# Starting each expert group from inside the block period, with paced scatters and earlier reuse of idle buffers in the tail

A Trainium2 kernel in Tile, reviewed for correctness before it was run.

## The reference

~~~python
import numpy as np
import jax
import jax.numpy as jnp
def _softmax(x, axis=-1):
    return jax.nn.softmax(x, axis=axis)
def _gelu(x):
    return jax.nn.gelu(x, approximate=True)
def _silu(x):
    return jax.nn.silu(x)
def _sigmoid(x):
    return jax.nn.sigmoid(x)
def _layernorm(x, axis=-1, eps=1e-05):
    m = jnp.mean(x, axis=axis, keepdims=True)
    v = jnp.var(x, axis=axis, keepdims=True)
    return (x - m) / jnp.sqrt(v + eps)
def _scatter_add(tgt, idx, src, axis=0):
    return tgt.at[idx].add(src)
def _segment_sum(src, seg, n):
    return jax.ops.segment_sum(src, seg, n)
kernel_name = 'mk_seq_preln_d1_jaxref_r4_e4cb5b'
def setup_inputs(seed: int=0):
    np.random.seed(seed)
    _w = jnp.asarray
    def _L0_attn_setup():
        import jax, jax.numpy as jnp
        import numpy as np
        LN_EPS = 1e-05
        WKV_EPS = 1e-08
        def _layernorm(x, g, b):
            mu = jnp.mean(x, axis=-1, keepdims=True)
            var = jnp.mean((x - mu) ** 2, axis=-1, keepdims=True)
            return (x - mu) * jax.lax.rsqrt(var + LN_EPS) * g + b
        def _time_mix(xn, Wr, Ww, Wk, Wv, Wo, time_decay):
            r = jax.nn.sigmoid(jnp.einsum('bsd,ed->bse', xn, Wr))
            w = -jnp.exp(jnp.einsum('bsd,ed->bse', xn, Ww))
            k = jnp.einsum('bsd,ed->bse', xn, Wk)
            v = jnp.einsum('bsd,ed->bse', xn, Wv)
            ewk = jnp.exp(w + k)
            decay = jnp.exp(time_decay)
            def step(carry, inp):
                num, den = carry
                e, vt = inp
                num = decay * num + e * vt
                den = decay * den + e
                wkv = num / (den + WKV_EPS)
                return ((num, den), wkv)
            B, S, D = xn.shape
            init = (jnp.zeros((B, D), xn.dtype), jnp.zeros((B, D), xn.dtype))
            (num_f, den_f), wkv = jax.lax.scan(step, init, (jnp.swapaxes(ewk, 0, 1), jnp.swapaxes(v, 0, 1)))
            wkv = jnp.swapaxes(wkv, 0, 1)
            out = jnp.einsum('bsd,ed->bse', r * wkv, Wo)
            final_state = jnp.stack([num_f, den_f], axis=1)
            return (out, final_state)
        def _channel_mix(xn, Wkey, Wval, Wrec):
            k = jnp.einsum('bsd,fd->bsf', xn, Wkey)
            k = jnp.square(jax.nn.relu(k))
            v = jnp.einsum('bsf,df->bsd', k, Wval)
            r = jax.nn.sigmoid(jnp.einsum('bsd,ed->bse', xn, Wrec))
            return r * v
        def _reference_tuple_inner(x, ln1_g, ln1_b, ln2_g, ln2_b, Wr, Ww, Wk, Wv, Wo, time_decay, time_first, Wkey, Wval, Wrec):
            tm, new_state = _time_mix(_layernorm(x, ln1_g, ln1_b), Wr, Ww, Wk, Wv, Wo, time_decay)
            x = x + tm
            x = x + _channel_mix(_layernorm(x, ln2_g, ln2_b), Wkey, Wval, Wrec)
            return (x, new_state)
        key = jax.random.key(seed)
        ks = jax.random.split(key, 16)
        B, S, D, F = (4, 512, 256, 1024)
        xavier_d = float(np.sqrt(6.0 / (D + D)))
        xavier_df = float(np.sqrt(6.0 / (D + F)))
        u = lambda k, sh, s: jax.random.uniform(k, sh, jnp.float32, -s, s)
        return {'x': jax.random.normal(ks[0], (B, S, D), jnp.float32), 'ln1_g': jnp.ones((D,), jnp.float32), 'ln1_b': jnp.zeros((D,), jnp.float32), 'ln2_g': jnp.ones((D,), jnp.float32), 'ln2_b': jnp.zeros((D,), jnp.float32), 'Wr': u(ks[1], (D, D), xavier_d), 'Ww': u(ks[2], (D, D), xavier_d), 'Wk': u(ks[3], (D, D), xavier_d), 'Wv': u(ks[4], (D, D), xavier_d), 'Wo': u(ks[5], (D, D), xavier_d), 'time_decay': jax.random.uniform(ks[6], (D,), jnp.float32, -1.0, 0.0), 'time_first': jax.random.uniform(ks[7], (D,), jnp.float32, -1.0, 1.0), 'Wkey': u(ks[8], (F, D), xavier_df), 'Wval': u(ks[9], (D, F), xavier_df), 'Wrec': u(ks[10], (D, D), xavier_d)}
    _L0_attn_in = _L0_attn_setup()
    def _L0_ffn_setup():
        import jax, jax.numpy as jnp
        import numpy as np
        DMODEL = 256
        N_EXPERTS = 32
        EXPERT_SIZE = 128
        N_HEADS = 4
        WEIGHT_SCALE = 1.0
        key = jax.random.key(seed)
        k0, k1, k2, k3 = jax.random.split(key, 4)
        x = jax.random.normal(k0, (2, 512, DMODEL), dtype=jnp.float32)
        expert_sel = jax.random.normal(k1, (N_EXPERTS, DMODEL), dtype=jnp.float32) * DMODEL ** (-0.5)
        keys = jax.random.normal(k2, (N_EXPERTS, DMODEL, EXPERT_SIZE), dtype=jnp.float32) * DMODEL ** (-0.5)
        values = jax.random.normal(k3, (N_EXPERTS, EXPERT_SIZE, DMODEL), dtype=jnp.float32) * (N_EXPERTS * EXPERT_SIZE) ** (-0.5)
        return {'x': x, 'expert_sel': expert_sel, 'keys': keys, 'values': values}
    _L0_ffn_in = _L0_ffn_setup()
    _d = {'L0_attn_x': _L0_attn_in['x'], 'L0_attn_ln1_g': _L0_attn_in['ln1_g'], 'L0_attn_ln1_b': _L0_attn_in['ln1_b'], 'L0_attn_ln2_g': _L0_attn_in['ln2_g'], 'L0_attn_ln2_b': _L0_attn_in['ln2_b'], 'L0_attn_Wr': _L0_attn_in['Wr'], 'L0_attn_Ww': _L0_attn_in['Ww'], 'L0_attn_Wk': _L0_attn_in['Wk'], 'L0_attn_Wv': _L0_attn_in['Wv'], 'L0_attn_Wo': _L0_attn_in['Wo'], 'L0_attn_time_decay': _L0_attn_in['time_decay'], 'L0_attn_time_first': _L0_attn_in['time_first'], 'L0_attn_Wkey': _L0_attn_in['Wkey'], 'L0_attn_Wval': _L0_attn_in['Wval'], 'L0_attn_Wrec': _L0_attn_in['Wrec'], 'L0_ffn_expert_sel': _L0_ffn_in['expert_sel'], 'L0_ffn_keys': _L0_ffn_in['keys'], 'L0_ffn_values': _L0_ffn_in['values']}
    _x0 = _d['L0_attn_x']
    _d['L0_attn_x'] = jax.random.normal(jax.random.fold_in(jax.random.key(seed), 1), (8, 1024, 256), dtype=_x0.dtype)
    del _x0
    return _d
def reference(L0_attn_x, L0_attn_ln1_g, L0_attn_ln1_b, L0_attn_ln2_g, L0_attn_ln2_b, L0_attn_Wr, L0_attn_Ww, L0_attn_Wk, L0_attn_Wv, L0_attn_Wo, L0_attn_time_decay, L0_attn_time_first, L0_attn_Wkey, L0_attn_Wval, L0_attn_Wrec, L0_ffn_expert_sel, L0_ffn_keys, L0_ffn_values):
    def _L0_attn_ref(x, ln1_g, ln1_b, ln2_g, ln2_b, Wr, Ww, Wk, Wv, Wo, time_decay, time_first, Wkey, Wval, Wrec):
        import jax, jax.numpy as jnp
        import numpy as np
        LN_EPS = 1e-05
        WKV_EPS = 1e-08
        def _layernorm(x, g, b):
            mu = jnp.mean(x, axis=-1, keepdims=True)
            var = jnp.mean((x - mu) ** 2, axis=-1, keepdims=True)
            return (x - mu) * jax.lax.rsqrt(var + LN_EPS) * g + b
        def _time_mix(xn, Wr, Ww, Wk, Wv, Wo, time_decay):
            r = jax.nn.sigmoid(jnp.einsum('bsd,ed->bse', xn, Wr))
            w = -jnp.exp(jnp.einsum('bsd,ed->bse', xn, Ww))
            k = jnp.einsum('bsd,ed->bse', xn, Wk)
            v = jnp.einsum('bsd,ed->bse', xn, Wv)
            ewk = jnp.exp(w + k)
            decay = jnp.exp(time_decay)
            def step(carry, inp):
                num, den = carry
                e, vt = inp
                num = decay * num + e * vt
                den = decay * den + e
                wkv = num / (den + WKV_EPS)
                return ((num, den), wkv)
            B, S, D = xn.shape
            init = (jnp.zeros((B, D), xn.dtype), jnp.zeros((B, D), xn.dtype))
            (num_f, den_f), wkv = jax.lax.scan(step, init, (jnp.swapaxes(ewk, 0, 1), jnp.swapaxes(v, 0, 1)))
            wkv = jnp.swapaxes(wkv, 0, 1)
            out = jnp.einsum('bsd,ed->bse', r * wkv, Wo)
            final_state = jnp.stack([num_f, den_f], axis=1)
            return (out, final_state)
        def _channel_mix(xn, Wkey, Wval, Wrec):
            k = jnp.einsum('bsd,fd->bsf', xn, Wkey)
            k = jnp.square(jax.nn.relu(k))
            v = jnp.einsum('bsf,df->bsd', k, Wval)
            r = jax.nn.sigmoid(jnp.einsum('bsd,ed->bse', xn, Wrec))
            return r * v
        def _reference_tuple_inner(x, ln1_g, ln1_b, ln2_g, ln2_b, Wr, Ww, Wk, Wv, Wo, time_decay, time_first, Wkey, Wval, Wrec):
            tm, new_state = _time_mix(_layernorm(x, ln1_g, ln1_b), Wr, Ww, Wk, Wv, Wo, time_decay)
            x = x + tm
            x = x + _channel_mix(_layernorm(x, ln2_g, ln2_b), Wkey, Wval, Wrec)
            return (x, new_state)
        return _reference_tuple_inner(x, ln1_g, ln1_b, ln2_g, ln2_b, Wr, Ww, Wk, Wv, Wo, time_decay, time_first, Wkey, Wval, Wrec)[0]
    def _L0_ffn_ref(x, expert_sel, keys, values):
        import jax, jax.numpy as jnp
        import numpy as np
        DMODEL = 256
        N_EXPERTS = 32
        EXPERT_SIZE = 128
        N_HEADS = 4
        WEIGHT_SCALE = 1.0
        B, S, D = x.shape
        xt = x.reshape(-1, D)
        N = xt.shape[0]
        sel_logits = jnp.einsum('nd,ed->ne', xt, expert_sel)
        gates = jax.nn.sigmoid(sel_logits)
        sel_val, sel_idx = jax.lax.top_k(gates, N_HEADS)
        gate_full = jnp.zeros_like(gates).at[jnp.arange(N)[:, None], sel_idx].set(sel_val)
        scores = jax.nn.relu(jnp.einsum('nd,edf->nef', xt, keys))
        scores = scores * gate_full[:, :, None]
        out = jnp.einsum('nef,efv->nv', scores, values)
        return out.reshape(B, S, -1)
    x = L0_attn_x
    x = x + _L0_attn_ref(_layernorm(x, axis=-1), L0_attn_ln1_g, L0_attn_ln1_b, L0_attn_ln2_g, L0_attn_ln2_b, L0_attn_Wr, L0_attn_Ww, L0_attn_Wk, L0_attn_Wv, L0_attn_Wo, L0_attn_time_decay, L0_attn_time_first, L0_attn_Wkey, L0_attn_Wval, L0_attn_Wrec)
    x = x + _L0_ffn_ref(_layernorm(x, axis=-1), L0_ffn_expert_sel, L0_ffn_keys, L0_ffn_values)
    return x
_drawn_inputs = setup_inputs
def setup_inputs(seed=0):
    import zlib
    import numpy as np
    out = dict(_drawn_inputs(seed))
    spreads = {'L0_attn_ln1_g': (1.0, 0.2),
     'L0_attn_ln1_b': (0.0, 0.1),
     'L0_attn_ln2_g': (1.0, 0.2),
     'L0_attn_ln2_b': (0.0, 0.288)}
    factors = {}
    for name, (base, spread) in spreads.items():
        noise = np.random.default_rng([zlib.crc32(name.encode()), seed]).standard_normal(out[name].shape)
        drawn = base * np.exp(spread * noise) if base else spread * noise
        out[name] = jnp.asarray(drawn.astype(out[name].dtype))
    for name, factor in factors.items():
        out[name] = (out[name] * factor).astype(out[name].dtype)
    return out
~~~

## The kernel before

This version passed the check below.

Parts that the change does not touch are left out, as marked.

~~~python
from contextlib import ExitStack
import concourse.bass as bass
import concourse.tile as tile
from concourse import mybir
from concourse._compat import with_exitstack
from concourse.masks import make_identity
F32 = mybir.dt.float32
BF16 = mybir.dt.bfloat16
U32 = mybir.dt.uint32
I32 = mybir.dt.int32
AF = mybir.ActivationFunctionType
ALU = mybir.AluOpType
AX = mybir.AxisListType
PSUM = bass.MemoryType.PSUM
DRAM = bass.MemoryType.DRAM
ET = mybir.EngineType
P = 128
EPS = 1e-5
WKV_EPS = 1e-8
TOP = 4
PAD = 4
TAGS = 8
NOWHERE = float(1 << 20)
RUN = 8
TS = 256
GROUPS = ((10, 6, 2.2, 4, 0.5), (5, 4, 1.6, 4, 0.7), (1, 2, 1.0, 2, 1.0))
# ... lines 27 to 38 left out
):
    nc = tc.nc
    B, S, D = x.shape
    F = w_key.shape[-1]
    NE = w_exp.shape[1]
    KC = D // P
    FC = F // P
    TB = 512
    NT = TB // P
    NB = S // TB
    SJ = TS // P
    DX = D + TAGS
    EW = KC * P + D
    const = ctx.enter_context(tc.tile_pool(name="const", bufs=1))
    keep = ctx.enter_context(tc.tile_pool(name="keep", bufs=1))
    p1 = ctx.enter_context(tc.tile_pool(name="p1", bufs=1))
    p2 = ctx.enter_context(tc.tile_pool(name="p2", bufs=2))
    p3 = ctx.enter_context(tc.tile_pool(name="p3", bufs=3))
    p4 = ctx.enter_context(tc.tile_pool(name="p4", bufs=4))
    p16 = ctx.enter_context(tc.tile_pool(name="p16", bufs=16))
    ps_a = ctx.enter_context(tc.tile_pool(name="ps_a", bufs=4, space=PSUM))
    ps_c = ctx.enter_context(tc.tile_pool(name="ps_c", bufs=4, space=PSUM))
    dram = ctx.enter_context(tc.tile_pool(name="dram", bufs=1, space=DRAM))
    blocks = [(b, n) for b in range(B) for n in range(NB)]
    groups, first = [], 0
    for size, *_ in GROUPS:
        groups.append(list(range(first, first + size)))
        first += size
    assert first == len(blocks)
    group_of = {i: g for g, members in enumerate(groups) for i in members}
    def load(i):
        b, n = blocks[i]
        xt = p3.tile([P, NT, D], F32, tag="x", name=f"x_{i}")
# ... lines 72 to 77 left out
    ident = const.tile([P, P], F32, name="ident")
    make_identity(nc, ident)
    nhalf = const.tile([P, NT], F32, name="nhalf")
    nc.gpsimd.memset(nhalf, -0.5)
    csb = const.tile([P, 5, KC], F32, name="csb")
    nc.scalar.dma_start(out=csb, in_=cols)
    att = const.tile([P, 6, KC, D], F32, name="att")
# ... lines 85 to 87 left out
    wkey = const.tile([P, KC, F], F32, name="wkey")
    nc.sync.dma_start(out=wkey, in_=w_key.rearrange("(c p) f -> p c f", p=P))
    wval = const.tile([P, FC, D], F32, name="wval")
    nc.sync.dma_start(out=wval, in_=w_val.rearrange("(c p) d -> p c d", p=P))
    wsel = const.tile([P, KC, NE], F32, name="wsel")
    nc.scalar.dma_start(out=wsel, in_=w_sel.rearrange("(c p) e -> p c e", p=P))
    wexp = const.tile([P, NE, EW], F32, name="wexp")
# ... lines 95 to 97 left out
    W_R, W_W, W_K, W_V, W_O, W_REC = range(6)
    edec = const.tile([P, KC], F32, name="edec")
    nc.scalar.activation(edec, csb[:, 4, :], AF.Exp)
    ones = const.tile([P, P], BF16, name="ones")
    nc.gpsimd.memset(ones, 1.0)
    before = const.tile([P, P], BF16, name="before")
# ... lines 104 to 107 left out
    for g, members in enumerate(groups):
        gt = len(members) * TB
        r = const.tile([P, NE], F32, name=f"region1_{g}")
        nc.gpsimd.iota(
# ... lines 112 to 114 left out
            channel_multiplier=0,
            allow_small_or_imprecise_dtypes=True,
        )
        region1.append(r)
        n_tiles.append(gt * TOP // TS + NE // 2)
        regions.append(NE * (gt + TS))
        xs.append(dram.tile([regions[g] + TS, DX], F32, name=f"xs_{g}"))
        ys.append(dram.tile([gt * TOP, D], F32, name=f"ys_{g}"))
    tile_no = const.tile([P, 1], F32, name="tile_no")
    nc.gpsimd.iota(
        tile_no, pattern=[[0, 1]], base=0, channel_multiplier=1, allow_small_or_imprecise_dtypes=True
    )
    place = const.tile([P, NT], F32, name="place")
    nc.gpsimd.iota(
# ... lines 129 to 131 left out
        channel_multiplier=TOP,
        allow_small_or_imprecise_dtypes=True,
    )
    acc_d = [dram.tile([TB, D], F32, name=f"acc_{i}") for i in range(len(blocks))]
# ... lines 136 to 139 left out
    def clear(g):
        zeros = p2.tile([P, DX], F32, tag="g", name=f"zeros_{g}")
# ... lines 142 to 145 left out
        for j in range(SJ):
            fills.append(
                nc.sync.dma_start(
                    out=front_rows[:, j * P : (j + 1) * P, :].rearrange("e p d -> p e d"),
                    in_=zeros[:, None, :].to_broadcast([P, NE, DX]),
                )
            )
            fills.append(
                nc.sync.dma_start(
                    out=xs[g][regions[g] + j * P : regions[g] + (j + 1) * P, :], in_=zeros
                )
            )
        for fill in fills:
            apart("scatter", g, fill)
    def moments(src, i, k):
        mv = p2.tile([P, NT, 2], F32, tag="mv", name=f"mv_{i}_{k}")
        for t in range(NT):
            st = p3.tile([P, 6], F32, tag="st", name=f"st_{i}_{k}_{t}")
# ... lines 164 to 166 left out
    def rsqrt(var, i, k):
        ve = p2.tile([P, NT], F32, tag="ve", name=f"ve_{i}_{k}")
        if i < 2 and k in "abc":
            nc.gpsimd.tensor_scalar(ve, var, EPS, None, ALU.add)
            rs = p2.tile([P, NT], F32, tag=f"rs_{k}", name=f"rs_{i}_{k}")
# ... lines 172 to 174 left out
        bits = p2.tile([P, NT], I32, tag="bits", name=f"bits_{i}_{k}")
        nc.vector.tensor_scalar(bits, ve.bitcast(I32), 1, None, ALU.logical_shift_right)
        rs = p2.tile([P, NT], F32, tag=f"rs_{k}", name=f"rs_{i}_{k}")
        nc.vector.tensor_scalar(rs.bitcast(I32), bits, -1.0, float(0x5F3759DF), ALU.mult, ALU.add)
        step = p2.tile([P, NT], F32, tag="step", name=f"step_{i}_{k}")
# ... lines 180 to 192 left out
    def transposed(src, c, i, k):
        ps = ps_a.tile([P, TB], F32, tag="a", name=f"tr_{i}_{k}_{c}")
# ... lines 195 to 197 left out
    def project(w, rhs, i, k):
        ps = ps_a.tile([P, TB], F32, tag="a", name=f"pj_{i}_{k}")
# ... lines 200 to 203 left out
    routed = {}
    stores = {g: [] for g in range(len(groups))}
    def norm_a(i):
        m = mine[i]
        xa = p2.tile([P, NT, D], F32, tag="xa", name=f"xa_{i}")
        mv, rs = norm(m["x"], xa, i, "a")
        vb = p2.tile([P, NT], F32, tag="vb", name=f"vb_{i}")
# ... lines 211 to 214 left out
    def norm_b(i):
        m = mine[i]
        xn = p2.tile([P, NT, D], F32, tag="xn", name=f"xn1_{i}")
# ... lines 218 to 222 left out
    def turn_b(i):
        m = mine[i]
        xT = p3.tile([P, KC, TB], F32, tag="xT", name=f"xT1_{i}")
# ... lines 226 to 231 left out
    def mix_wk(i, c):
        m = mine[i]
        if c == 0:
            m["rw"] = p1.tile([P, KC, TB], F32, tag="rw", name=f"rw_{i}")
            m["tail"] = p2.tile([P, 2, KC], F32, tag="tail", name=f"tail_{i}")
        es = slice(c * P, (c + 1) * P)
        ps = project(lambda k: att[:, W_W, k, es], m["xT1"], i, f"w{c}")
        ek = p2.tile([P, TB], F32, tag="ek", name=f"ek_{i}_{c}")
# ... lines 240 to 244 left out
    def mix_vr(i, c):
# ... lines 246 to 248 left out
        ev = p2.tile([P, TB], F32, tag="ev", name=f"ev_{i}_{c}")
# ... lines 250 to 253 left out
    def mix_scan(i, c):
        n = blocks[i][1]
        m = mine[i]
        ek, ev, rc, tail = m["ek", c], m["ev", c], m["rw"][:, c, :], m["tail"]
        last = mine[i - 1]["tail"] if n else None
        num0 = last[:, 0, c : c + 1] if n else 0.0
        den0 = last[:, 1, c : c + 1] if n else 0.0
        decay = edec[:, c : c + 1].to_broadcast([P, TB])
        nc.vector.tensor_tensor_scan(ek, decay, ek, den0, ALU.mult, ALU.add)
# ... lines 263 to 270 left out
    def mix_out(i):
        m = mine[i]
        rw = m["rw"]
        for h in range(NT // 2):
            ps = ps_a.tile([P, 2, D], F32, tag="a", name=f"tm_{i}_{h}")
# ... lines 276 to 287 left out
    def scale_shift(src, i, k):
        mv = moments(src, i, k)
        rs = rsqrt(mv[:, :, 1], i, k)
        nb = p2.tile([P, NT], F32, tag=f"nb_{k}", name=f"nb_{i}_{k}")
# ... lines 292 to 304 left out
    def apply_c(i):
        m = mine[i]
        m["xn2"] = p2.tile([P, NT, D], F32, tag="xn", name=f"xn2_{i}")
        apply(m["xa"], m["xn2"], *m["c"])
    def turn_c(i):
        m = mine[i]
        xT = p3.tile([P, KC, TB], F32, tag="xT", name=f"xT2_{i}")
# ... lines 312 to 317 left out
    def receptance(i):
# ... lines 319 to 321 left out
        for h in range(NT // 2):
            ps = ps_a.tile([P, 2, D], F32, tag="a", name=f"rec_{i}_{h}")
# ... lines 324 to 333 left out
            sg = p2.tile([P, 2, D], F32, tag="sg", name=f"sg_{i}_{h}")
            nc.scalar.activation(sg, ps, AF.Tanh, scale=0.5)
            m["sg"].append(sg)
        m["cm"] = [ps_c.tile([P, 2, D], F32, tag="c", name=f"cm_{i}_{h}") for h in range(NT // 2)]
    def keys_of(i, f):
        m = mine[i]
        ps = project(lambda k: wkey[:, k, f * P : (f + 1) * P], m["xT2"], i, f"f{f}")
        k2 = p3.tile([P, TB], F32, tag="k2", name=f"k2_{i}_{f}")
# ... lines 342 to 344 left out
    def values_of(i, f):
        m = mine[i]
        k2 = m.pop(("k2", f))
        for t in range(NT):
            nc.tensor.matmul(
                m["cm"][t // 2][:, t % 2, :],
                k2[:, t * P : (t + 1) * P],
                wval[:, f, :],
                start=(f == 0 and t % 2 == 0),
                stop=(f == FC - 1),
                skip_group_check=True,
            )
    def channel(i, f):
# ... lines 358 to 372 left out
    def apply_d(i):
        m = mine[i]
        m["x3"] = p2.tile([P, NT, DX], F32, tag="x3", name=f"x3_{i}")
        apply(m["x"], m["x3"], *m["d"])
    def turn_d(i):
        m = mine[i]
        xT = p3.tile([P, KC, TB], F32, tag="xT", name=f"xT3_{i}")
# ... lines 380 to 382 left out
    def gates_of(i):
        m = mine[i]
        xT = m["xT3"]
        ps = ps_a.tile([P, NT, NE], F32, tag="a", name=f"lg_{i}")
# ... lines 387 to 395 left out
        el = p1.tile([P, NT, NE], F32, tag="el", name=f"el_{i}")
        nc.scalar.activation(el, ps, AF.Exp, scale=-1.0)
        nc.vector.tensor_scalar(el, el, 1.0, None, ALU.add)
        ga = p2.tile([P, NT, NE + PAD], F32, tag="ga", name=f"ga_{i}")
        nc.vector.memset(ga[:, :, NE:], -1.0)
        nc.vector.reciprocal(ga[:, :, :NE], el)
        m8 = p2.tile([P, NT, 8], F32, tag="m8", name=f"m8_{i}")
        rp = p1.tile([P, NT, NE + PAD], F32, tag="rp", name=f"rp_{i}")
# ... lines 404 to 408 left out
        chosen = p2.tile([P, NT, NE], BF16, tag="chosen", name=f"chosen_{i}")
        nc.vector.tensor_tensor(chosen, ga[:, :, :NE], rp[:, :, :NE], ALU.not_equal)
        m["ga"], m["chosen"] = ga, chosen
    def rows_of(i):
        m = mine[i]
        g = group_of[i]
        chosen = m["chosen"]
        ps = ps_a.tile([P, NT, NE], F32, tag="a", name=f"rank_{i}")
        prior = counted.get(g)
        nc.tensor.matmul(ps, before, chosen, start=True, stop=False, skip_group_check=True)
        for s in range(1, NT):
            nc.tensor.matmul(
# ... lines 421 to 423 left out
                start=False,
                stop=(s == NT - 1 and prior is None),
                skip_group_check=True,
            )
        total = p2.tile([P, NT, NE], BF16, tag="total", name=f"total_{i}")
        if prior is not None:
            nc.tensor.matmul(ps, ones, prior, start=False, stop=True, skip_group_check=True)
        key = p2.tile([P, NT, NE], F32, tag="key", name=f"key_{i}")
        nc.vector.tensor_tensor(key, ps, region1[g][:, None, :].to_broadcast([P, NT, NE]), ALU.add)
        nc.vector.tensor_tensor(key, key, chosen, ALU.mult)
        k8 = p2.tile([P, NT, 8], F32, tag="k8", name=f"k8_{i}")
        for t in range(NT):
            nc.vector.max(k8[:, t, :], key[:, t, :])
        tc.keep_in_program_order(
            nc.vector.tensor_scalar(
                m["x3"][:, :, D], place, float(groups[g].index(i) * TB * TOP), None, ALU.add
            )
        )
        nc.vector.tensor_copy(m["x3"][:, :, D + 1 :], k8[:, :, : TAGS - 1])
        row = p2.tile([P, NT, TOP], U32, tag="row", name=f"row_{i}")
        nc.vector.tensor_scalar(row, k8[:, :, :TOP], -1.0, None, ALU.add)
        chosen_sum = p2.tile([P, NE], F32, tag="csum", name=f"csum_{i}")
# ... lines 446 to 450 left out
        m["row"], m["key"], m["k8"] = row, key, k8
    waiting = []
    own_names = set()
    def scatter(i):
        waiting.extend((i, t, k) for t in range(NT) for k in range(TOP))
    def behind_others(s):
        own_names.add(s.ins.name)
        for other in reversed(nc.cur_bb.bb.instructions):
            if other.engine == ET.Pool and other.name not in own_names:
                tc.add_manual_dep(
# ... lines 461 to 465 left out
                return
    def post(count):
        for i, t, k in waiting[:count]:
            m = mine[i]
            g = group_of[i]
            s = nc.gpsimd.indirect_dma_start(
                out=xs[g],
# ... lines 473 to 475 left out
            )
            apart("scatter", g, s)
            behind_others(s)
        del waiting[:count]
    def gates_by_row(i):
        m = mine[i]
        eq = p1.tile([P, NT, NE], F32, tag="eq", name=f"eq_{i}")
        gate = keep.tile([P, NT, TOP], F32, name=f"gate_{i}")
# ... lines 484 to 490 left out
    tables = {}
    blocks_over = []
    def tile_table(g):
        T = n_tiles[g]
        H = TS // 2
        assert T <= P
        scratch = p2.tile([P, NT * D], F32, tag="xn", name=f"scratch_{g}")
        taken = [0]
        def small(shape, name, dtype=F32):
            size = 1
            for n in shape:
                size *= n
            words = size // 2 if dtype == BF16 else size
            part = scratch[:, taken[0] : taken[0] + words]
            taken[0] += words
            part = part if dtype == F32 else part.bitcast(dtype)
            return part.rearrange("p (a b) -> p a b", a=shape[0]) if len(shape) == 2 else part
        ps = ps_a.tile([P, NE], F32, tag="a", name=f"count_{g}")
        nc.tensor.matmul(ps, ones, counted[g][:, 0, :], start=True, stop=True)
        up = small([NE], "up", I32)
        nc.vector.tensor_scalar(up, ps, float(H - 1), None, ALU.add)
# ... lines 512 to 575 left out
        )
        yield
        stride = len(groups[g]) * TB + TS
        diag = small([2, P], "diag", BF16)
        ps = ps_a.tile([P, 2, P], F32, tag="a", name=f"all_{g}")
        for k in range(2):
            nc.vector.tensor_scalar(diag[:, k, :], ident, say[:, 0, k : k + 1], None, ALU.mult)
        nc.tensor.matmul(ps, ones, diag, start=True, stop=True)
        limit = p1.tile([P, 2, P], F32, tag="limit", name=f"limit_{g}")
        nc.vector.tensor_scalar(limit, ps, float(stride), float(stride + TS // 2), ALU.mult, ALU.add)
        ps = ps_a.tile([4, P], F32, tag="a", name=f"tr_say_{g}")
        nc.tensor.transpose(ps, say.rearrange("p a b -> p (a b)"), ident)
        table = keep.tile([4, P], I32, name=f"table_{g}")
        nc.vector.tensor_copy(table, ps)
        tables[g] = table, limit
    WHY = "made from counts that sum to the group's choices"
    def experts(g, pause):
        table, limit = tables[g]
        T = n_tiles[g]
        EXPERT, ROW = range(0, 4, 2)
# ... lines 596 to 598 left out
        def value(t, column, half, engine):
            start = t - t % RUN if t < whole_only else t - (t - whole_only) % RUN
            if (engine, start, column, half) not in ahead:
                stop = min(start + RUN, whole_only if t < whole_only else T)
                _, ahead[engine, start, column, half] = nc.values_load_multi_w_load_instructions(
                    table[column + half : column + half + 1, start:stop],
                    engines=[engine],
                    min_val=0,
                    max_val=most[column],
                    skip_runtime_bounds_check_because=WHY,
                )
            return ahead[engine, start, column, half][t - start]
        def parts(t):
            return [(0, 0, SJ)] if t < whole_only else [(j, j, j + 1) for j in range(SJ)]
        latest = {}
        def pinned(ins):
            before_it = latest.get(ins.ins.engine)
            if before_it is not None:
                tc.add_manual_dep(
                    ins.ins,
                    before_it,
                    mybir.DependencyInfo(mybir.DependencyClass.NoSync, mybir.DependencyReason.DATA),
                    reason="the tiles keep their order",
                )
            latest[ins.ins.engine] = ins.ins.name
            return ins
        def fetch(t):
            tag = "xT" if blocks_over and t % 2 else "xg"
            xg = p3.tile([P, SJ, DX], F32, tag=tag, name=f"xg_{g}_{t}")
            for half, j0, j1 in parts(t):
                at = value(t, ROW, half, ET.SP)
                n = j1 - j0
                source = xs[g][bass.ds(at, n * P), :].rearrange("(p j) d -> p j d", j=n)
                nc.sync.dma_start(out=xg[:, j0:j1, :], in_=source)
            return xg
        def places(t, xg):
            later = p2.tile([P, SJ, TOP], F32, tag="later", name=f"later_{g}_{t}")
            pinned(
                nc.vector.tensor_tensor(
                    later,
                    xg[:, :, D + 1 : D + 1 + TOP],
                    limit[:, :, t : t + 1].to_broadcast([P, SJ, TOP]),
                    ALU.is_gt,
                )
            )
            order = p2.tile([P, SJ], F32, tag="order", name=f"order_{g}_{t}")
            pinned(nc.vector.tensor_reduce(order, later, AX.X, ALU.add))
            to = p16.tile([P, SJ], U32, tag="to", name=f"to_{g}_{t}")
            pinned(nc.vector.tensor_tensor(to, order, xg[:, :, D], ALU.add))
            return to
        def keys(t):
            ks = []
            for half, _, _ in parts(t):
                e = value(t, EXPERT, half, ET.DVE)
                key = p4.tile([P, KC * P], F32, tag="key", name=f"key_{g}_{t}_{half}")
                pinned(nc.vector.tensor_copy(key, wexp[:, bass.ds(e, 1), : KC * P]))
                ks.append(key)
            return ks
        def turn(t, xg):
            ps = ps_a.tile([P, KC, TS], F32, tag="a", name=f"trx_{g}_{t}")
            for c in range(KC):
                for j in range(SJ):
                    last = pinned(
                        nc.tensor.transpose(
                            ps[:, c, j * P : (j + 1) * P], xg[:, j, c * P : (c + 1) * P], ident
                        )
                    )
            return ps, last
        def hidden(t, xgT, ks):
            ps = ps_a.tile([P, TS], F32, tag="a", name=f"ph_{g}_{t}")
            for key, (_, j0, j1) in zip(ks, parts(t)):
                cols = slice(j0 * P, j1 * P)
                for c in range(KC):
                    last = pinned(
                        nc.tensor.matmul(
                            ps[:, cols],
                            key[:, c * P : (c + 1) * P],
                            xgT[:, c, cols],
                            start=(c == 0),
                            stop=(c == KC - 1),
                        )
                    )
            return ps, last
        def result(t, hs):
            ps = ps_c.tile([P, SJ, D], F32, tag="c", name=f"po_{g}_{t}")
            for half, j0, j1 in parts(t):
                e = value(t, EXPERT, half, ET.PE)
                for j in range(j0, j1):
                    last = pinned(
                        nc.tensor.matmul(
                            ps[:, j, :],
                            hs[:, j * P : (j + 1) * P],
                            wexp[:, bass.ds(e, 1), KC * P :],
                            start=True,
                            stop=True,
                        )
                    )
            return ps, last
        def send(yg, to):
            for j in range(SJ):
                s = nc.gpsimd.indirect_dma_start(
                    out=ys[g],
                    out_offset=bass.IndirectOffsetOnAxis(ap=to[:, j : j + 1], axis=0),
                    in_=yg[:, j, :],
                    in_offset=None,
                    bounds_check=len(groups[g]) * TB * TOP - 1,
                    oob_is_err=False,
                )
                apart("store", g, s)
        def after(ins, pe):
            if pinned(ins) and pe is not None:
                tc.add_manual_dep(
                    ins.ins,
                    pe.ins.name,
                    mybir.DependencyInfo(mybir.DependencyClass.Sync, mybir.DependencyReason.DATA),
                    reason="one signal for three stages",
                )
        fetched, turned, made, ks, to = {}, {}, {}, {}, {}
        STAGE = 2
        coming = 0
        for step in range(T + 2 * STAGE):
            while coming < min(T, step + (5 if blocks_over else 3)):
                fetched[coming] = fetch(coming)
                coming += 1
            if step == 0:
                for _ in range(pause):
                    yield
            r, h = step - 2 * STAGE, step - STAGE
            signal = None
            if 0 <= r < T:
                po, signal = result(r, made.pop(r))
            if 0 <= h < T:
                ph, signal = hidden(h, turned.pop(h), ks.pop(h))
            if step < T:
                xg = fetched.pop(step)
                trx, signal = turn(step, xg)
            if step < T:
                xgT = turned[step] = p3.tile([P, KC, TS], F32, tag="xgT", name=f"xgT_{g}_{step}")
                move = nc.scalar.copy if g else nc.vector.tensor_copy
                after(move(xgT, trx), signal)
                to[step] = places(step, xg)
            if step < T:
                ks[step] = keys(step)
            if 0 <= h < T:
                hs = made[h] = p3.tile([P, TS], F32, tag="hs", name=f"hs_{g}_{h}")
                after(nc.scalar.activation(hs, ph, AF.Relu), signal)
            if 0 <= r < T:
                tag = "k2" if blocks_over and r % 2 else "yg"
                yg = p3.tile([P, SJ, D], F32, tag=tag, name=f"yg_{g}_{r}")
                after(nc.scalar.copy(yg, po), signal)
                send(yg, to.pop(r))
            yield
    def combine(g):
        parts = [(i, t) for i in groups[g] for t in range(NT)]
        got, sums = [], {}
        def begin(j):
            i, t = parts[j]
            if t == 0:
                sums[i] = p3.tile([P, NT, D], F32, tag="x", name=f"ac_{i}")
                nc.sync.dma_start(out=sums[i], in_=acc_d[i].rearrange("(t p) d -> p t d", p=P))
        def gather(j):
            i, t = parts[j]
            tags = ("g", "xn", "xa") if blocks_over else ("g",)
            g4 = p2.tile([P, TOP, D], F32, tag=tags[j % len(tags)], name=f"g_{i}_{t}")
            first = TOP * (groups[g].index(i) * TB + t * P)
            rows = ys[g][first : first + TOP * P, :].rearrange("(p k) d -> p k d", k=TOP)
            nc.sync.dma_start(out=g4, in_=rows)
            got.append((j, [g4[:, k, :] for k in range(TOP)]))
        def add():
            j, rows = got.pop(0)
            i, t = parts[j]
            ac = sums[i][:, t, :]
            for k, gk in enumerate(rows):
                nc.vector.scalar_tensor_tensor(
                    ac, gk, routed[i][:, t, k : k + 1], ac, ALU.mult, ALU.add
                )
            return j
        def end(j):
            i, t = parts[j]
            b, n = blocks[i]
            if i == total_blocks - 1:
                rows = out[b, n * TB + t * P : n * TB + (t + 1) * P, :]
                nc.sync.dma_start(out=rows, in_=sums[i][:, t, :])
            elif t == NT - 1:
                rows = out[b, n * TB : (n + 1) * TB, :].rearrange("(t p) d -> p t d", p=P)
                nc.sync.dma_start(out=rows, in_=sums[i])
        begin(0)
        yield
        added = []
        for j in range(len(parts)):
            if j + 1 < len(parts):
                begin(j + 1)
            gather(j)
            while len(got) > (5 if blocks_over else 1):
                added.append(add())
            while len(added) > 1:
                end(added.pop(0))
            yield
        while got or added:
            if got:
                added.append(add())
            if len(added) > 1 or not got:
                end(added.pop(0))
            yield
    total_blocks = len(blocks)
    background = []
    def advance():
        post(1)
        for entry in list(background):
            entry[1] += 1.0
            while entry[1] > 0.0:
                try:
                    entry[1] -= 1.0 / next(entry[0])
                except StopIteration:
                    background.remove(entry)
                    break
    def drain():
        while background:
            advance()
    def beside(stream):
        next(stream)
        background.append([stream, 0.0])
    def do(piece, i, *args):
        if 0 <= i < total_blocks:
            piece(i, *args)
    def period(i):
        do(norm_d, i - 1)
        if i:
            do(mix_wk, i + 1, 0)
        advance()
        do(turn_c, i)
        if i:
            do(mix_vr, i + 1, 0)
        advance()
        do(apply_d, i - 1)
        do(fetch_block, i + 2)
        do(receptance, i)
        advance()
        do(channel, i, 0)
        if i:
            do(mix_scan, i + 1, 0)
        advance()
        if i:
            do(mix_wk, i + 1, 1)
        do(turn_d, i - 1)
        do(norm_a, i + 2)
        advance()
        do(channel, i, 1)
        advance()
        if i:
            do(mix_vr, i + 1, 1)
        advance()
        do(channel, i, 2)
        do(mix_scan, i + 1, 1)
        advance()
        do(gates_of, i - 1)
        do(channel, i, 3)
        do(norm_b, i + 2)
        advance()
        do(channel, i, 4)
        advance()
        do(mix_out, i + 1)
        do(norm_c, i + 1)
        advance()
        do(channel, i, 5)
        do(rows_of, i - 1)
        do(scatter, i - 1)
        do(turn_b, i + 2)
        advance()
        do(channel, i, 6)
        advance()
        do(channel, i, 7)
        do(gates_by_row, i - 1)
        advance()
        do(apply_c, i + 1)
        do(channel_end, i)
        advance()
    STEPS = 16
    norm_a(0)
    norm_b(0)
    turn_b(0)
    mix_wk(0, 0)
    mix_vr(0, 0)
    norm_a(1)
    mix_wk(0, 1)
    mix_scan(0, 0)
    mix_vr(0, 1)
    norm_b(1)
    mix_scan(0, 1)
    turn_b(1)
    clear(0)
    mix_wk(1, 0)
    mix_vr(1, 0)
    mix_out(0)
    norm_c(0)
    mix_wk(1, 1)
    mix_vr(1, 1)
    apply_c(0)
    mix_scan(1, 0)
    done = set()
    def expert_group(g, wait, tiles, pause, sums):
        making = tile_table(g)
        next(making)
        for _ in range(wait):
            yield 1.0
        for _ in making:
            pass
        while g and ("tiles", g - 1) not in done:
            yield 1.0
        for _ in experts(g, 0 if g else 4):
            yield tiles
        done.add(("tiles", g))
        for _ in range(pause):
            yield 1.0
        while g and ("sums", g - 1) not in done:
            yield 1.0
        for _ in combine(g):
            yield sums
        done.add(("sums", g))
    for i in range(total_blocks + 1):
        for g, (size, *pace) in enumerate(GROUPS):
            if i == groups[g][-1] + 2:
                post(len(waiting))
                beside(expert_group(g, *pace))
        period(i)
        if i < 2:
            clear(i + 1)
        elif i < 6:
            load_experts(i - 2)
    blocks_over.append(True)
    post(len(waiting))
    beside(expert_group(len(groups) - 1, *GROUPS[-1][1:]))
    drain()
def kernel(
    L0_attn_x, L0_attn_ln1_g, L0_attn_ln1_b, L0_attn_ln2_g, L0_attn_ln2_b, L0_attn_Wr, L0_attn_Ww,
    L0_attn_Wk, L0_attn_Wv, L0_attn_Wo, L0_attn_time_decay, L0_attn_time_first, L0_attn_Wkey,
    L0_attn_Wval, L0_attn_Wrec, L0_ffn_expert_sel, L0_ffn_keys, L0_ffn_values,
):
    import numpy as np
    import concourse.bacc as bacc
    from concourse.bass_utils import run_bass_kernel_spmd
    a = np.asarray
    x = a(L0_attn_x)
    D = x.shape[-1]
    vectors = (L0_attn_ln1_g, L0_attn_ln1_b, L0_attn_ln2_g, L0_attn_ln2_b, L0_attn_time_decay)
    weights = (L0_attn_Wr, L0_attn_Ww, L0_attn_Wk, L0_attn_Wv, L0_attn_Wo, L0_attn_Wrec)
    keys = a(L0_ffn_keys)
    NE, _, ES = keys.shape
    given = {
        "x": x,
        "cols": np.stack([a(v) for v in vectors]).reshape(len(vectors), D // P, P).transpose(2, 0, 1),
        "w_att": np.stack([a(w).T for w in weights]),
        "w_key": a(L0_attn_Wkey).T,
        "w_val": a(L0_attn_Wval).T,
        "w_sel": a(L0_ffn_expert_sel).T,
        "w_exp": np.concatenate(
            [
                keys.reshape(NE, D // P, P, ES).transpose(2, 0, 1, 3).reshape(P, NE, -1),
                a(L0_ffn_values).transpose(1, 0, 2),
            ],
            axis=-1,
        ),
    }
    nc = bacc.Bacc("TRN2", target_bir_lowering=False, num_devices=1)
    arrays, args = {}, []
    for name, v in given.items():
        v = np.ascontiguousarray(v)
        arrays[f"in_{name}"] = v
        args.append(nc.dram_tensor(f"in_{name}", v.shape, mybir.dt.from_np(v.dtype), kind="ExternalInput").ap())
    args.append(nc.dram_tensor("out_0", x.shape, F32, kind="ExternalOutput").ap())
    with tile.TileContext(nc) as tc:
        rwkv_then_routed_experts(tc, *args)
    r = run_bass_kernel_spmd(nc, [arrays], core_ids=[0])
    return r.results[0]["out_0"]
~~~

## The change

The change starts a group's tile table and expert stream as soon as the last block of that group is routed, instead of at the next period boundary. The bulk `post(len(waiting))` is replaced by four scatters per `advance()` for a group's last block, and the expert stream yields until none of its group's scatters are waiting. For the last two periods routing moves ahead of `mix_out`. The larger prefetch and the borrowed buffers (`blocks_over`) are switched on before the final period, so the tail overlaps more work.

~~~diff
--- before.py
+++ after.py
@@ -802,9 +802,10 @@
             yield
     total_blocks = len(blocks)
     background = []
     def advance():
-        post(1)
+        last_of_group = waiting and waiting[0][0] in [members[-1] for members in groups]
+        post(4 if last_of_group else 1)
         for entry in list(background):
             entry[1] += 1.0
             while entry[1] > 0.0:
                 try:
@@ -820,8 +821,14 @@
         background.append([stream, 0.0])
     def do(piece, i, *args):
         if 0 <= i < total_blocks:
             piece(i, *args)
+    def route(i):
+        do(rows_of, i)
+        do(scatter, i)
+        for g, (_, *pace) in enumerate(GROUPS):
+            if i == groups[g][-1]:
+                beside(expert_group(g, *pace))
     def period(i):
         do(norm_d, i - 1)
         if i:
             do(mix_wk, i + 1, 0)
@@ -856,14 +863,16 @@
         do(norm_b, i + 2)
         advance()
         do(channel, i, 4)
         advance()
+        if i + 1 >= total_blocks:
+            route(i - 1)
         do(mix_out, i + 1)
         do(norm_c, i + 1)
         advance()
         do(channel, i, 5)
-        do(rows_of, i - 1)
-        do(scatter, i - 1)
+        if i + 1 < total_blocks:
+            route(i - 1)
         do(turn_b, i + 2)
         advance()
         do(channel, i, 6)
         advance()
@@ -902,8 +911,10 @@
         for _ in range(wait):
             yield 1.0
         for _ in making:
             pass
+        while any(group_of[i] == g for i, _, _ in waiting):
+            yield 1.0
         while g and ("tiles", g - 1) not in done:
             yield 1.0
         for _ in experts(g, 0 if g else 4):
             yield tiles
@@ -915,20 +926,15 @@
         for _ in combine(g):
             yield sums
         done.add(("sums", g))
     for i in range(total_blocks + 1):
-        for g, (size, *pace) in enumerate(GROUPS):
-            if i == groups[g][-1] + 2:
-                post(len(waiting))
-                beside(expert_group(g, *pace))
+        if i == total_blocks:
+            blocks_over.append(True)
         period(i)
         if i < 2:
             clear(i + 1)
         elif i < 6:
             load_experts(i - 2)
-    blocks_over.append(True)
-    post(len(waiting))
-    beside(expert_group(len(groups) - 1, *GROUPS[-1][1:]))
     drain()
 def kernel(
     L0_attn_x, L0_attn_ln1_g, L0_attn_ln1_b, L0_attn_ln2_g, L0_attn_ln2_b, L0_attn_Wr, L0_attn_Ww,
     L0_attn_Wk, L0_attn_Wv, L0_attn_Wo, L0_attn_time_decay, L0_attn_time_first, L0_attn_Wkey,
~~~

## The check

The check is the build for the chip, then a run in the instruction-level simulator with its race detector on. The run must end, and the outputs must be finite and agree with the reference within bounds. The ways it can end:

A. it passes
B. a data race: two accesses to the same memory (SBUF, PSUM or DRAM) that nothing orders, a PSUM bank conflict among them
C. a semaphore race: a wait that different increments can meet, or an increment or clear that is not ordered with a wait and can change what the wait sees
D. deadlock or hang: instructions wait on each other for ever, whether the build finds the cycle, the simulator stops, or the run times out
E. NaN or inf turns up in an output or on the way
F. wrong values: finite, but they differ from the reference by more than the check allows
G. a read of memory that was never written or still holds another tile's data, or an access out of bounds
H. the build refuses the kernel: no space, an operand or instruction that the hardware rules do not allow, or a check of the builder such as low-precision accumulation
I. the chip stops the program with an error

## The review, before the run

**Scatter before fetch (xs[g]).** The old bulk post guaranteed that every scatter was traced before any `fetch`. That guarantee now rests on `while any(group_of[i] == g for i, _, _ in waiting): yield 1.0`, which stands before `experts`. `post` runs first in each `advance`, including in `drain`, so the loop ends.

Each period has 15 advances and each block queues 16 entries.
- `route(9)`: 9 left of block 8 plus 16. These take nine single posts, then four posts of 4, and finish at advance 9 of period 11.
- `route(14)`: 5 left of block 13 plus 16, finished at advance 4 of period 16.
- `route(15)`: 16, finished at advance 14 of period 16.

No `post(4)` crosses a group.

**x3, two slots: the place that deserves the least trust.** `apply_d(10)` in period 11 follows advance 2, when three scatters of block 8 are still unposted. They are traced at advances 3, 4 and 5. `x3_10` needs the slot of `x3_8`, so it waits for scatters traced after it.

The old version already did this with one scatter in period 9 and two in period 10, the last at advance 4. The third now falls after `norm_a(13)`, and `behind_others` orders it after the latest foreign Pool instruction.

Suppose `norm_a(13)` issued Pool work that needs `x_13`. The chain would be: `x_13` needs the slot of `x_10`, held until `apply_d(10)`; that needs `x3_10`, hence `x3_8`, hence this very scatter. That would be a cycle at build.

The visible `rsqrt` uses Pool only for `i < 2` and vector operations otherwise. The bodies of `norm` and the end of `norm_a` are hidden, so this is likely safe but not closed. `apply` cannot be on Pool, or period 9 of the old version would have locked.

**row.** `row_10` is written after advance 11 of period 11, when all posts of `row_8` are traced. Safe.

**xn, two slots.**
- `scratch_0` sits between `xn1_12` and `xn2_11`. `turn_b(12)` follows at once and frees a slot for `xn2_11`. The table finishes at advance 2 of period 11, before `norm_b(13)`. Safe.
- `scratch_1` meets no live xn tile.
- `scratch_2` can find both slots held by `combine(0)` gathers, about j=7 and j=10, whose `add()` is traced later. Those adds need only `g4`, `sums` and `routed`, not the scratch, so they can run first. This is a wait, not a cycle.

**xT, three slots, with `blocks_over` in period 16.** Steps 0 and 1 of group 1 take slots for tiles 1, 3 and 5, then `xT3_15` queues. Its slot comes from tile 1, whose `turn` and `places` are already traced. Later odd tiles wait at most on a tile consumed in the same step. Block 14's posts need nothing from `xT3_15`. Safe.

**k2, xa, x.** `channel(15)` ends in period 15, so k2 is idle. The visible uses of xa end with `apply_c(15)`, and the hidden ones should end by period 15. `x_15` is freed by `apply_d(15)`. Six gathers over three tags of two buffers fit.

**limit, one slot.** `limit_2` is written while `experts(1)` still reads `limit_1`. The old drain did the same. It holds one of four `ps_a` banks and nothing in `experts(1)` needs it.

**Counts and gates.** `counted[g]` is complete after `rows_of` of the last block, and `route` calls it first. `gates_by_row` still precedes any `combine` of its group.

**Generators.** Period 0 calls `route(-1)`, which matches no group. `beside` is called outside the iteration of `advance`. An empty `waiting` selects `post(1)`, which does nothing.

**Numerics and bounds.** No arithmetic, offset or shape changes. DRAM reads stay after their writes in trace order, so the tracked dependencies order them as before. The four scatters per step go to the same Pool queue that took the larger bulk post.

Chances: A 0.61, B 0.05, C 0.01, D 0.25, E 0.01, F 0.03, G 0.02, H 0.02, I 0.00.

Forecast: A.

## The result

The version passed the check.

## An earlier try

An earlier version of this change produced NaN or inf:

~~~text
NonfiniteError: xs_0_119 has 19272 nan elements, 28.515625%
~~~

From that version to this one:

~~~diff
--- before.py
+++ after.py
@@ -906,18 +906,20 @@
     mix_scan(1, 0)
     done = set()
     def expert_group(g, wait, tiles, pause, sums):
         making = tile_table(g)
         next(making)
         for _ in range(wait):
             yield 1.0
         for _ in making:
             pass
+        while any(group_of[i] == g for i, _, _ in waiting):
+            yield 1.0
         while g and ("tiles", g - 1) not in done:
             yield 1.0
         for _ in experts(g, 0 if g else 4):
             yield tiles
         done.add(("tiles", g))
         for _ in range(pause):
             yield 1.0
         while g and ("sums", g - 1) not in done:
             yield 1.0
~~~

## Which parts matter

Each of these was run through the same check:

- the change without its part at lines 806 to 806 (from `post(1)`) of the kernel before: passed the check
- the change without its part at lines 906 to 906 (from `while g and ("tiles", g - 1) not in done:`) of the kernel before: produced NaN or inf ("NonfiniteError: xs_0_119 has 19272 nan elements, 28.515625%")
- the change without its part at lines 919 to 930 (from `for g, (size, *pace) in enumerate(GROUPS):`) of the kernel before: deadlocked ("DeadlockException: Deadlock detected! / Tile ga_12_12097 (needed by I-12098, InstMemset from kernel.py::400) is waiting for a slot of tag 'ga' of pool 'p2' (bufs=2); all of that tag's slots are held by ga_10_6015, ga_11_9043. / Tile x_14_7861 (needed by I-7862, InstDMACopy from kernel.py::72) is waiting for a slot of tag 'x' of pool 'p3' (bufs=3); all of that tag's slots are held by x_11_4270, x_12_4721, x_13_5346.")

## Why

**Scatter before fetch is the point the runs decide.** Tile tracks dependencies in the order in which the code issues instructions. A `fetch` issued before a scatter into `xs[g]` is therefore ordered ahead of it and can read rows nobody has written. The old bulk `post(len(waiting))` ruled this out. Now `while any(group_of[i] == g for i, _, _ in waiting):` does. `post` runs first in each `advance`, so the loop ends.

Without those two lines, the earlier try and the matching run both fail with `xs_0_119 has 19272 nan elements, 28.515625%`. That percentage makes the read 67584 elements, which is 256 rows of `DX` = 264. The NaN part is 73 × 264 elements, the size of 73 whole rows of one tile.

Counted from the code:
- `route(9)` leaves 9 + 16 = 25 scatters waiting.
- `beside` takes the first of the six waits of group 0, and five advances take the rest.
- At the sixth advance the table is made and tiles 0 to 2 are fetched. Six scatters are out and 19 are not.
- 19 × 128 = 2432 rows over 32 experts is 76 rows each on average. That is the size of the 73 found, a fit and not a proof.

**Four scatters per advance is not a safety measure.** The run that keeps `post(1)` passed. There the wait loop simply lasts longer: the 25 scatters need 25 advances instead of 13.

**x3, two slots.** `apply_d(10)` in period 11 comes after advance 2, and three scatters that read `x3_8` are issued later, at advances 3, 4 and 5. The last of them follows `norm_a(13)`. The build accepts this, so nothing that scatter is ordered behind needs `x3_10`.

The run with `post(1)` stretches the same pattern further. By the same count, `apply_d(11)` in period 12 precedes four scatters of block 9, two of them after `norm_a(14)`, and `apply_d(15)` precedes eight of block 13. It passed too.

**One start per group.** `route` starts each expert stream, and the old starts after the loop header and after the loop are gone. The run that keeps lines 919 to 930 has both, so group 0 is started by `route(9)` in period 10 and again before period 11.

That build deadlocked. In code order `ga_10` and `ga_11` come before `ga_12`, and `x_11` to `x_13` before `x_14`. The later tiles wait for slots the earlier ones still hold. Those are the ends of a longer chain that the message does not print.

One cycle follows from the code. The first `limit_0` comes first and is read by every `places` of the first stream. The second `limit_0` is written later and waits for that single slot. The second stream's `xg` tiles wait for the second `limit_0` in `places`. Later `xg` tiles of the first stream are first written after those and need their slots. That this cycle is the one the build met is not shown.

**Tail reuse.** `blocks_over` is now set before period 16, so odd tiles take "xT" beside `xT3_15`. `turn_d(15)` gets its slot from a tile whose `turn` and `places` are already issued. The passing build confirms there is no cycle.

**Not settled.** No run isolates the early `blocks_over` or the move of `route` ahead of `mix_out` (not run). The run that kept lines 919 to 930 mixes the late `blocks_over` with the double start.

## On a chip

No chip run is shown, and the change's gain is a matter of timing. The Trainium skill's page on DMA says that DMAs on one queue do not order each other and only the full completion count does, so the order of scatter and fetch on a chip rests on the waits Tile emits. The skill's SBUF page adds that Vector work in a two-port mode can hold up descriptors written for the GpSimd queue, so the paced scatters may land at another pace than simulated.

## The review in hindsight

The forecast was right, and the deciding step is its first: "That guarantee now rests on `while any(group_of[i] == g for i, _, _ in waiting): yield 1.0`, which stands before `experts`." Both runs without that loop gave NaN. Its counts (25 waiting at `route(9)`, the last scatter at advance 9 of period 11) agree with the code.

The place the review trusted least was the third scatter, which follows `norm_a(13)` in period 11; it was left open because the body of `norm` and the end of `norm_a` are not printed. The review said so and did not overclaim. The passing run closes it, and the run with `post(1)` closes it with more scatters behind.

It also checked that `beside` is called outside the loop over `background`, but did not mention that each group is now started only once, the property whose loss accompanies the deadlock. That is a small omission, since the diff plainly removes the old starts.

## What to carry to other kernels

When a consumer stream is started earlier, find what used to force all its producers to be issued first, and check that something still does. Tile orders accesses by issue order, so a read issued too soon is not held back for a later write and can read unwritten or stale memory. Count the producers still queued at the step where the first read is issued; here a wait on the queue itself was what held, while the faster posting was not needed. When a start moves, also check that the old start is gone: the run that kept both did not build.
